# A change to a kernel

A Trainium2 kernel in Tile. Each change is traced through the code before it is run; then its result is given, and at the end why.

## The inputs

From the reference program:

~~~python
kernel_name = 'mk_conv_seq_d4_conv_nhwc64_59bde8'
~~~

The reference program's inputs, by name, type and shape:

~~~text
x: float32 [4, 64, 64, 64]
L0_conv_Wq: float32 [64, 64]
L0_conv_bq: float32 [64]
L0_conv_Wk: float32 [64, 64]
L0_conv_bk: float32 [64]
L0_conv_Wv: float32 [64, 64]
L0_conv_bv: float32 [64]
L0_conv_gamma: float32 [1]
L1_conv_w_theta: float32 [64, 8]
L1_conv_w_phi: float32 [64, 8]
L1_conv_w_g: float32 [64, 32]
L1_conv_w_o: float32 [32, 64]
L1_conv_b_o: float32 [64]
L1_conv_u_theta: float32 [8]
L1_conv_u_phi: float32 [8]
L1_conv_u_g: float32 [32]
L1_conv_u_o: float32 [64]
L1_conv_sigma: float32 []
L2_conv_gn_w: float32 [64]
L2_conv_gn_b: float32 [64]
L2_conv_Wq: float32 [64, 64]
L2_conv_bq: float32 [64]
L2_conv_Wk: float32 [64, 64]
L2_conv_bk: float32 [64]
L2_conv_Wv: float32 [64, 64]
L2_conv_bv: float32 [64]
L2_conv_Wp: float32 [64, 64]
L2_conv_bp: float32 [64]
L3_conv_gamma: float32 [64]
L3_conv_beta: float32 [64]
L3_conv_wq: float32 [64, 64]
L3_conv_bq: float32 [64]
L3_conv_wk: float32 [64, 64]
L3_conv_bk: float32 [64]
L3_conv_wv: float32 [64, 64]
L3_conv_bv: float32 [64]
L3_conv_wp: float32 [64, 64]
L3_conv_bp: float32 [64]
~~~

## The kernel

This version passes the check below. Parts that the changes do not touch are left out, as marked.

~~~python
from contextlib import ExitStack
import concourse.bass as bass
import concourse.tile as tile
from concourse import mybir
from concourse.bass import ds
from concourse.masks import make_identity
FP = mybir.dt.float32
I32 = mybir.dt.int32
AF = mybir.ActivationFunctionType
ALU = mybir.AluOpType
AX = mybir.AxisListType
PSUM = bass.MemoryType.PSUM
SUM_MIN, SUM_MAX = 1e-25, 1e30
def general_path(tc: tile.TileContext, a: dict, out: bass.AP):
    ctx = ExitStack()
    with ctx:
        nc = tc.nc
        x = a["x"]
        B, H, W, C = x.shape
        N = H * W
        P = 128
        NB = N // P
        CH = 1024
        NCH = N // CH
        const = ctx.enter_context(tc.tile_pool(name="const", bufs=1))
        small = ctx.enter_context(tc.tile_pool(name="small", bufs=4))
# ... lines 27 to 30 left out
        p_p = ctx.enter_context(tc.tile_pool(name="p", bufs=9))
        pt_p = ctx.enter_context(tc.tile_pool(name="pt", bufs=3))
        o_p = ctx.enter_context(tc.tile_pool(name="o", bufs=2))
        ps_s = ctx.enter_context(tc.tile_pool(name="ps_s", bufs=2, space=PSUM))
        ps_t = ctx.enter_context(tc.tile_pool(name="ps_t", bufs=2, space=PSUM))
        ps_o = ctx.enter_context(tc.tile_pool(name="ps_o", bufs=2, space=PSUM))
        def s_tile():
            return ps_s.tile([P, CH], FP, tag="s", name="s")
        def t_tile():
            return ps_t.tile([P, 512], FP, tag="t", name="t")
        def o_tile():
            return ps_o.tile([P, 512], FP, tag="o", name="o")
# ... lines 43 to 50 left out
        def ctile(shape, name):
            return const.tile(shape, FP, tag=name, name=name)
        def column(dst, src):
            nc.scalar.dma_start(dst, src.rearrange("(c o) -> c o", o=1))
        def rows(dst, src):
            nc.scalar.dma_start(dst, src.partition_broadcast(dst.shape[0]))
        ident = ctile([P, P], "ident")
        make_identity(nc, ident)
        ones = ctile([C, C], "ones")
# ... lines 60 to 64 left out
        for base, mult in ((0, 1), (C // 8 - 1, -1)):
# ... lines 66 to 70 left out
        def twice(name, src):
            t = ctile([C, 2, C], name)
            for i in range(2):
                nc.scalar.dma_start(t[:, i, :], src)
            return t.rearrange("p i f -> p (i f)")
# ... lines 76 to 80 left out
        wq0, wk0 = twice("wq0", a["L0_conv_Wq"]), twice("wk0", a["L0_conv_Wk"])
        bq0, bk0 = column_twice("bq0", a["L0_conv_bq"]), column_twice("bk0", a["L0_conv_bk"])
        wv0 = ctile([C, C], "wv0")
# ... lines 84 to 90 left out
        gw2, gb2 = ctile([C, C], "gw2"), ctile([C, C], "gb2")
        rows(gw2, a["L2_conv_gn_w"])
        rows(gb2, a["L2_conv_gn_b"])
        bqk2 = ctile([P, 2, C], "bqk2")
        rows(bqk2[:, 0, :], a["L2_conv_bq"])
        rows(bqk2[:, 1, :], a["L2_conv_bk"])
        bv2 = column_twice("bv2", a["L2_conv_bv"])
        bp2 = ctile([C, 1], "bp2")
        column(bp2, a["L2_conv_bp"])
        wq3, wk3 = twice("wq3", a["L3_conv_wq"]), twice("wk3", a["L3_conv_wk"])
        bq3, bk3 = column_twice("bq3", a["L3_conv_bq"]), column_twice("bk3", a["L3_conv_bk"])
        wv3 = ctile([C, C], "wv3")
        nc.scalar.dma_start(wv3, a["L3_conv_wv"])
        bv3 = ctile([P, C], "bv3")
        rows(bv3, a["L3_conv_bv"])
        wp3 = ctile([C + 1, C], "wp3")
        nc.scalar.dma_start(wp3[:C, :], a["L3_conv_wp"])
        nc.scalar.dma_start(wp3[C : C + 1, :], a["L3_conv_bp"].rearrange("(o c) -> o c", o=1))
        g3, b3 = ctile([C, 1], "g3"), ctile([C, 1], "b3")
        column(g3, a["L3_conv_gamma"])
        column(b3, a["L3_conv_beta"])
        wl2 = ctile([C, 4, C], "wl2")
# ... lines 113 to 117 left out
        w2 = ctile([C, 3, C], "w2")
# ... lines 119 to 121 left out
        wqk2 = w2[:, 0:2, :].rearrange("p i f -> p (i f)")
        wv2 = w2[:, 2, :]
        wp2 = ctile([P, C], "wp2")
        nc.vector.tensor_copy(wp2[:C, :], wt[:C, 3, :])
        nc.vector.tensor_copy(wp2[C:, :], wt[:C, 3, :])
        def spectral(n, dsts):
# ... lines 128 to 132 left out
            def col(name):
# ... lines 134 to 161 left out
        D8, D2 = C // 8, C // 2
# ... lines 163 to 171 left out
        def scores(dst, q, blk, k, c, kk, step):
            for i in range(2):
                r = slice(i * step, i * step + kk)
                nc.tensor.matmul(
                    dst[:, ds(i * 512, 512)],
                    q[r, ds(blk * P, P)],
                    k[r, ds(c * CH + i * 512, 512)],
                    start=True, stop=True,
                )
        def project(dst, w, rhs, m, evacuate):
            for c in range(NCH):
                s = s_tile()
                for i in range(2):
                    nc.tensor.matmul(
                        s[:m, ds(i * 512, 512)], w, rhs[:, ds(c * CH + i * 512, 512)],
                        start=True, stop=True,
                    )
                evacuate(c, dst, s)
        def biased(bias):
            def evacuate(c, dst, s):
                if c % 2 == 0:
                    nc.vector.tensor_scalar(dst[:, ds(c * CH, CH)], s, bias, None, ALU.add)
                else:
                    nc.scalar.activation(dst[:, ds(c * CH, CH)], s, AF.Identity, bias=bias)
# ... lines 196 to 204 left out
        def attention(q, k, v, kk, step, nch, d, group, finish):
            units = NB * nch
            st = {}
            nms, os, on = {}, {}, {}
# ... lines 209 to 248 left out
            def combine(blk, o):
# ... lines 250 to 252 left out
                if i == 0:
                    on[g] = o_p.tile([P, group, d], FP, tag=f"on{d}", name="on")
                if nch == 1:
                    total = o[:, 0, :]
                else:
                    least = small.tile([P, 1], FP, tag="least", name="least")
# ... lines 259 to 265 left out
                    total = small.tile([P, d], FP, tag="total", name="total")
                    nc.vector.tensor_reduce(total, ow.rearrange("p c f -> p f c"), AX.X, ALU.add)
                rz = small.tile([P, 1], FP, tag="rz", name="rz")
# ... lines 269 to 282 left out
        def transposed(o, d, name):
# ... lines 284 to 286 left out
            oT = o_p.tile([d, 512], FP, tag=name, name=name)
# ... lines 288 to 293 left out
        def layer0(xin):
            xT = xa("x0")
# ... lines 296 to 305 left out
            acc = [o_tile(), o_tile(), t_tile(), t_tile()]
            LAG = 6
            ps, vs, nms, zs = {}, {}, {}, {}
            for u in range(NB * NCH + LAG):
                if u < NB * NCH:
# ... lines 311 to 320 left out
                    if c == NCH - 1:
                        least = small.tile([P, 1], FP, tag="least", name="least")
# ... lines 323 to 326 left out
                        rz = small.tile([P, 1], FP, tag="rz", name="rz")
# ... lines 328 to 354 left out
        def layer1(x1):
# ... lines 356 to 366 left out
            M = N // 4
# ... lines 368 to 374 left out
            def finish(i, o):
                oT = transposed(o, D2 + 1, "oT1")
                cols = ds(i * 512, 512)
                t = t_tile()
                nc.tensor.matmul(t[:C, :], wo1, oT, start=True, stop=True)
                nc.vector.scalar_tensor_tensor(
                    x2[:, cols], t[:C, :], sigma1, x1[:, cols], ALU.mult, ALU.add
                )
# ... lines 383 to 388 left out
        def layer2(x2):
# ... lines 390 to 414 left out
            xn = xa("xn2").rearrange("p (h c) -> p h c", c=H)
# ... lines 416 to 450 left out
            def finish(g, o):
                for r in range(2):
                    t = t_tile()
                    rr = slice(r * C, (r + 1) * C)
                    nc.tensor.matmul(t[:C, :], wp2[rr, :], o[rr, :, 0:H], start=True, stop=True)
                    nc.vector.scalar_tensor_tensor(
                        x3v[:, r, 8 * g : 8 * g + 8, :], t[:C, :].rearrange("p (t c) -> p t c", c=H), bp2,
                        x2v[:, r, 8 * g : 8 * g + 8, :], ALU.add, ALU.add,
                    )
            attention(q, k, v, H, H, NCH, H + 1, 8, finish)
            return x3
        def layer3(x3, dst):
# ... lines 463 to 484 left out
            def finish(g, o):
                oT = transposed(o, C + 1, "oT3")
                t = t_tile().rearrange("p (i f) -> p i f", f=C)
                for i in range(4):
                    nc.tensor.matmul(t[:, i, :], oT[:, ds(i * P, P)], wp3, start=True, stop=False)
                    nc.tensor.matmul(
                        t[:, i, :], h[:, ds((g * 4 + i) * P, P)], ident[:C, :C], start=False, stop=True
                    )
                y = o_p.tile([P, 4, C], FP, tag="y", name="y")
                nc.vector.tensor_copy(y, t[:, 0:4, :])
                nc.sync.dma_start(dst[:, g * 4 : g * 4 + 4, :], y)
# ... lines 496 to 504 left out
def fast_path(tc: tile.TileContext, a: dict, out: bass.AP, bad):
    nc = tc.nc
    x = a["x"]
    B, H, W, C = x.shape
    N = H * W
    P = 128
    W2 = W // 2
    S = N // 2
    NC = S // 512
    NB = N // P
    D8, D2 = C // 8, C // 2
    MID, END = 0, 1
    ctx = ExitStack()
# ... lines 518 to 529 stand in the diff
    quarter = lambda q: slice(q * 32, q * 32 + 32)
    chunk = lambda c: ds(c * 512, 512)
    wide = lambda j: ds(j * 1024, 1024)
    every = slice(0, P)
    def tokens(ap):
        return ap.rearrange("(k r) (i w) c -> r w k i c", r=4, i=2)
    def load_x(st):
        st["xin"] = t = x_tile("xin").rearrange("p (k i c) -> p k i c", i=2, c=C)
        src = tokens(x[st["b"]])
# ... lines 539 to 541 left out
    def ctile(shape, name):
        return const.tile(shape, FP, tag=name, name=name)
    load = [nc.scalar.dma_start]
    def column(name, src, reps=2):
        t = ctile([P, 1], name)
        n = P // reps
        for i in range(reps):
            load[0](t[i * n : (i + 1) * n, :], src.rearrange("(c o) -> c o", o=1))
        return t
    def rows(dst, src):
        load[0](dst, src.partition_broadcast(dst.shape[0]))
    def diagonal(name, src):
        t = ctile([P, P], name)
        nc.gpsimd.memset(t, 0.0)
        for i in range(2):
            load[0](t[half(i), half(i)], src)
        return t
    def fourfold(name, src):
        t = ctile([P, P], name)
        for i in range(2):
            for j in range(2):
                load[0](t[half(i), half(j)], src)
        return t
    state = [{"b": b} for b in range(B)]
    load_x(state[0])
    ident = ctile([P, P], "ident")
# ... lines 568 to 587 stand in the diff
        n = src.shape[-1]
        t = small.tile([P, W2], FP, tag="newton", name="newton")[:, 0:n]
        nc.gpsimd.tensor_tensor(dst, src, minus_half[:, 0:n], ALU.pow)
        nc.vector.tensor_tensor(t, dst, dst, ALU.mult)
        nc.vector.tensor_tensor(t, t, src, ALU.mult)
        nc.vector.tensor_scalar(t, t, -0.5, 1.5, ALU.mult, ALU.add)
        nc.vector.tensor_tensor(dst, dst, t, ALU.mult)
    now = [0]
    due, before, urgent = {}, {}, []
    back = {"gen": iter(()), "at": None, "credit": 0.0, "tempo": 1.0}
    def background(tempo, *phases):
        def pieces():
            for ph in phases:
                yield from ph
        assert back["at"] is None
        back.update(gen=pieces(), credit=0.0, tempo=tempo)
        back["at"] = next(back["gen"], None)
# ... lines 605 to 615 left out
    def step(first=None):
        back["credit"] = min(back["credit"] + back["tempo"], 2.0)
        for f in before.pop(now[0], ()):
            f()
        if first is not None:
            first()
        work = due.pop(now[0], [])
        for n, f in enumerate(work):
            if n == len(work) // 2:
                advance(MID)
            f()
        if not work:
            advance(MID)
        advance(END)
        now[0] += 1
    def until(st, *names):
        while not all(n in st for n in names):
            yield MID
    def evacuate(on, dst, src, bias=None):
        if on == "DVE":
            if bias is None:
                nc.vector.tensor_copy(dst, src)
            else:
                nc.vector.tensor_scalar(dst, src, bias, None, ALU.add)
        elif bias is None:
            nc.scalar.copy(dst, src)
        else:
            nc.scalar.activation(dst, src, AF.Identity, bias=bias)
    def project_stacked(on, dst, w, rhs, bias=None):
        for j in range(NC // 2):
            yield MID
            s = s_tile()
# ... lines 648 to 663 stand in the diff
            s = s_tile()
            for k in range(8):
                nc.tensor.matmul(s[:, ds(k * P, P)], rhs[:, ds((g * 8 + k) * P, P)], w, start=True, stop=True)
            nc.vector.tensor_tensor(
                v[:, g * 16 : g * 16 + 16, :], s.rearrange("p (k f) -> p k f", f=C),
                bias.unsqueeze(1).to_broadcast([P, 16, C]), ALU.add,
            )
    def before0(on, st):
        xin = st.pop("xin")
        xT = st["x"] = x_tile("xT")
        for g in range(2):
            yield MID
            s = s_tile()
# ... lines 677 to 693 stand in the diff
                zs[m] = small.tile([P, NC], FP, tag="z0", name="z0")
            s = s_tile()
# ... lines 696 to 702 stand in the diff
            nc.scalar.activation(p, s, AF.Exp, accum_out=zs[m][:, c : c + 1])
            if c == NC - 1:
                nc.vector.tensor_reduce(zsum[:, m : m + 1], zs.pop(m), AX.X, ALU.add)
                nc.vector.reciprocal(rz[:, m : m + 1], zsum[:, m : m + 1])
        def scale(t):
            vs = scaled[t] = z_p.tile([P, C], FP, tag="vs", name="vs", bufs=1)
# ... lines 709 to 714 left out
        def add(t, e, n, vs):
            if 0 <= t < pairs:
                m, c = divmod(2 * t + n, NC)
                if m == 0 and e == 0:
                    acc[c] = acc_tile()
                for i in range(2):
                    nc.tensor.matmul(
                        acc[c][half(i), :], vs[half(e), :], ps[2 * t + n][half(e), chunk(i)],
                        start=(m == 0 and e == 0), stop=(m == NB - 1 and e == 1),
                    )
                    yield
        def adds(t, n):
            lower, upper = add(t, 0, n, scaled[t]), add(t - 1, 1, n, scaled[t])
            for row_tile in (lower, upper) * 3:
                next(row_tile, None)
            if n == 1:
                del scaled[t]
                for u in (2 * t - 2, 2 * t - 1):
                    ps.pop(u, None)
        def finish():
# ... lines 735 to 743 stand in the diff
            g = start + t + 3
            before.setdefault(g, []).append(lambda t=t: scale(t))
            due.setdefault(g, []).extend([lambda t=t, n=n: adds(t, n) for n in range(2)])
        due[start + pairs + 3].append(finish)
# ... lines 748 to 754 stand in the diff
        yield from project_stacked(on, th, wth1, x1)
        M = N // 4
        NK = M // P
        rest = x_tile("pg")
        pg, g = rest[:, 0:M], rest[:, M : M + NK * 32].rearrange("p (k f) -> p k f", f=32)
        for c in range(NC):
            yield MID
            s = s_tile()
# ... lines 763 to 779 left out
        ps, accs, zaccs, os = {}, {}, {}, {}
        def scores(j, k):
            ss = [s_tile() for e in range(2)]
            for e in range(2):
                for i in range(2):
                    r = slice((2 * e + i) * 32, (2 * e + i) * 32 + D8)
                    nc.tensor.matmul(ss[e][:, chunk(i)], pg[r, ds(k * P, P)], th[r, chunk(2 * j + e)], start=True, stop=True)
            ps[j, k] = pk = [p_tile() for e in range(2)]
            for e in range(2):
                nc.scalar.activation(pk[e], ss[e], AF.Exp)
# ... lines 790 to 813 stand in the diff
                nc.tensor.matmul(
# ... lines 815 to 856 stand in the diff
            c, j = divmod(u, NB)
            s = s_tile()
# ... lines 859 to 865 stand in the diff
            nc.scalar.activation(p, s, AF.Exp)
            if j == 1:
                zaccs[c] = z_p.tile([P, 1024], FP, tag="zacc", name="zacc")
            if j >= 1:
                nc.vector.tensor_tensor(zaccs[c], ps[u - 1] if j == 1 else zaccs[c], p, ALU.add)
        def then(u):
            c, j = divmod(u, NB)
# ... lines 873 to 875 left out
            for e in range(2):
                for i in range(2):
                    nc.tensor.matmul(
                        accs[c][e][half(i), :], v[half(e), j, :], p[half(e), chunk(i)],
                        start=(j == 0), stop=(j == NB - 1),
                    )
            if j == NB - 1:
                o = os[c] = o_tile("o")
# ... lines 884 to 900 stand in the diff
            due.setdefault(g, []).extend([lambda u=u: then(u) for u in (2 * t, 2 * t + 1)])
        for t in range(pairs):
            step(lambda: (first(2 * t), first(2 * t + 1)))
        return 0
    def before2(on, st):
        x2 = st["x"]
        G = H // 2
        xc, xn = x_tile("xc"), x_tile("xn")
        grouped = lambda ap: ap.rearrange("p (g r) -> p g r", r=S // G)
        small_tile = lambda name: small.tile([P, G], FP, tag=name, name=name)
        halves = [(slice(i * G // 2, (i + 1) * G // 2), wide(i)) for i in range(2)]
        stat, mean = small_tile("stat2"), small_tile("mean2")
        for gs, sl in halves:
            yield MID
            nc.vector.tensor_reduce(stat[:, gs], grouped(x2[:, sl]), AX.X, ALU.add)
        yield MID
        t = s_tile()[:, 0:G]
        nc.tensor.matmul(t, avg2, stat, start=True, stop=True)
# ... lines 919 to 925 stand in the diff
        stat = small_tile("stat2")
        yield MID
        for gs, sl in halves:
            yield MID
            if on == "ACT":
                nc.scalar.activation(xn[:, sl], xc[:, sl], AF.Square)
            else:
                nc.vector.tensor_tensor(xn[:, sl], xc[:, sl], xc[:, sl], ALU.mult)
# ... lines 934 to 942 left out
        nc.vector.tensor_tensor(
            fac, gw2.rearrange("p (g j) -> p g j", j=2), rstd.unsqueeze(2).to_broadcast([P, G, 2]), ALU.mult
        )
        xn = xn.rearrange("p (w h) -> p w h", h=H)
        xcv, fac = xc.rearrange("p (h w) -> p h w", w=W2), fac.rearrange("p g j -> p (g j)")
        for i in range(2):
            hs = slice(i * H // 2, (i + 1) * H // 2)
            yield MID
            nc.vector.tensor_tensor(
# ... lines 952 to 983 stand in the diff
        for g in range(2):
            yield MID
            s = s_tile()
            for i in range(2):
                for e in range(2):
                    nc.tensor.matmul(
# ... lines 990 to 1023 stand in the diff
        col = lambda name: small.tile([P, 1], FP, tag=name, name=name)
        stat = small.tile([P, 2], FP, tag="stat3", name="stat3")
        sums, mean = col("sums3"), col("mean3")
        for i in range(2):
            yield MID
            nc.vector.tensor_reduce(stat[:, i : i + 1], h[:, wide(i)], AX.X, ALU.add)
        yield MID
        nc.vector.tensor_tensor(sums, stat[:, 0:1], stat[:, 1:2], ALU.add)
        t = s_tile()[:, 0:1]
        nc.tensor.matmul(t, avg3, sums, start=True, stop=True)
# ... lines 1034 to 1046 left out
        sums = col("sums3")
        nc.vector.tensor_tensor(sums, stat[:, 0:1], stat[:, 1:2], ALU.add)
        yield MID
        t = s_tile()[:, 0:1]
        nc.tensor.matmul(t, avg3, sums, start=True, stop=True)
        var, fac = col("var3"), col("fac3")
        nc.vector.tensor_scalar(var, t, 1e-3, None, ALU.add)
        inverse_root(fac, var)
        nc.vector.tensor_tensor(fac, fac, g3, ALU.mult)
# ... lines 1056 to 1091 stand in the diff
            out=avg16, in_=avg16, compare_op=ALU.is_ge, fill=0.0, base=base,
            pattern=[[-mult * D8, 16], [0, D8]], channel_multiplier=mult,
        )
    avg3 = ctile([P, 2, 8, D8], "avg3")
    for i in range(2):
        nc.gpsimd.tensor_tensor(avg3[:, i, :, :], avg16[:, 0:8, :], avg16[:, 8:16, :], ALU.add)
    avg3 = avg3.rearrange("p i g j -> p (i g j)")
# ... lines 1099 to 1118 stand in the diff
    w2 = ctile([P, 4, C], "w2")
    wqk2 = w2[:, 0:2, :].rearrange("p i f -> p (i f)")
    wv2, wp2 = w2[:, 2, :], w2[:, 3, :]
    wth1, wpg1 = ctile([P, P], "wth1"), ctile([P, P], "wpg1")
    wo1 = [ctile([P, P], f"wo1_{e}") for e in range(2)]
    for t in (wth1, wpg1, *wo1):
        nc.gpsimd.memset(t, 0.0)
    spectra = (
        ("theta", [(wth1[half(q % 2), q * 32 : q * 32 + D8], half(q % 2), slice(0, D8)) for q in range(4)]),
        ("phi", [(wpg1[:, q * 32 : q * 32 + D8], every, slice(0, D8)) for q in range(4)]),
        ("g", [(wpg1[:, q * 32 + D8 : q * 32 + 2 * D8], every, slice(q * D8, q * D8 + D8)) for q in range(4)]),
        ("o", [(wo1[q // 2][quarter(q), half(q % 2)], quarter(q), slice(0, C)) for q in range(4)]),
    )
    at = 10 * C
    loaded = {}
# ... lines 1134 to 1156 stand in the diff
            inverse_root(dst, t)
            nc.vector.tensor_tensor(dst, dst, t, ALU.mult)
            nc.vector.tensor_scalar(dst, dst, 1e-12, None, ALU.add)
            nc.vector.reciprocal(dst, dst)
        for n, dsts in spectra:
            w, u, s, vb = loaded[n]
            r, d = a["L1_conv_w_" + n].shape
            col = lambda name: small.tile([P, 1], FP, tag=name, name=name)
# ... lines 1165 to 1181 left out
            nc.vector.tensor_reduce(sq, u, AX.X, ALU.add)
            inverse_norm(rn, sq)
            nc.vector.tensor_scalar(u, s, rn, None, ALU.mult)
            nc.vector.tensor_tensor(u, s, u, ALU.mult)
            nc.vector.tensor_reduce(rs, u, AX.X, ALU.add)
            nc.vector.reciprocal(rs, rs)
            if n == "o":
# ... lines 1189 to 1194 stand in the diff
    def alone(*phases):
# ... lines 1196 to 1230 stand in the diff
    free = layer2(s3, free)
    drain()
    background(0.6, before3("ACT", s3))
    free = layer3(s2, free)
    drain()
# ... lines 1236 to 1247 stand in the diff
    nc.tensor.matmul(t[0:1, 0:1], least[:, 0:1], ones[:, 0:1], start=True, stop=True)
    nc.vector.tensor_copy(bad, t[0:1, 0:1])
    ctx.close()
def conv_seq_kernel(tc: tile.TileContext, a: dict, out: bass.AP):
    nc = tc.nc
    with tc.tile_pool(name="flag", bufs=1) as flag:
# ... lines 1254 to 1289 left out
~~~

## The check

Each version is built for the chip and then run in the instruction-level simulator with its race detector on. The run must end, and the outputs must be finite and agree with the reference within bounds. A version can fail by a data race, a semaphore race, a deadlock, NaN or inf, wrong values, a read of memory that it has not written, or a refusal by the build. The simulator fills memory that was never written with NaN and refuses most reads of bytes that still belong to an earlier tile. Tile gives a tile its slot at its first write; tiles of one tag take their slots in the order in which the code first writes them, while other ready work may be reordered; a deadlock over slots is found when the kernel is built.

## Change 1, to the kernel above

~~~diff
--- before.py
+++ after.py
@@ -518,12 +518,11 @@
     ctx.enter_context(tc.manual_schedule())
     pool = lambda name, bufs, **kw: ctx.enter_context(tc.tile_pool(name=name, bufs=bufs, **kw))
     const, small = pool("const", 1), pool("small", 2)
-    x_p, xx_p, p_p, z_p, o_p = pool("x", 10), pool("xx", 3), pool("p", 10), pool("z", 2), pool("o", 2)
+    x_p, p_p, z_p, o_p = pool("x", 16), pool("p", 10), pool("z", 2), pool("o", 2)
     ps_s, ps_a = pool("ps_s", 2, space=PSUM), pool("ps_a", 4, space=PSUM)
     s_tile = lambda: ps_s.tile([P, 1024], FP, tag="s", name="s")
     acc_tile = lambda: ps_a.tile([P, 512], FP, tag="a", name="acc")
     x_tile = lambda name: x_p.tile([P, S], FP, tag="x", name=name)
-    twofold = lambda name: xx_p.tile([P, 2, S], FP, tag="xx", name=name)
     p_tile = lambda: p_p.tile([P, 1024], FP, tag="p", name="p")
     o_tile = lambda name: o_p.tile([P, 512], FP, tag=name, name=name)
     half = lambda i: slice(i * C, (i + 1) * C)
@@ -568,20 +567,46 @@
     make_identity(nc, ident)
     ones = ctile([P, P], "ones")
     nc.gpsimd.memset(ones, 1.0)
-    wq0, wk0, wv0 = fourfold("wq0", a["L0_conv_Wq"]), diagonal("wk0", a["L0_conv_Wk"]), diagonal("wv0", a["L0_conv_Wv"])
-    bq0, bk0 = column("bq0", a["L0_conv_bq"]), column("bk0", a["L0_conv_bk"])
+    def twice(dst, src):
+        for i in range(2):
+            load[0](dst[half(i), :], src)
+    scratch = x_tile("scratch")
+    form = {}
+    def load_form(n, at, wq, wk, bq):
+        w, b = scratch[:, at : at + P].rearrange("p (j f) -> p j f", j=2), scratch[0:C, at + P : at + P + 1]
+        twice(w[:, 0, :], wq)
+        twice(w[:, 1, :], wk)
+        load[0](b, bq.rearrange("(c o) -> c o", o=1))
+        form[n] = w, b, scratch[0:C, at + P + 1 : at + 3 * P + 1].rearrange("p (j f) -> p j f", j=2)
+    def quadratic_form(n, factor):
+        w, b, wT = form[n]
+        t = s_tile()
+        for j in range(2):
+            nc.tensor.transpose(t[0:C, ds(j * P, P)], w[:, j, :], ident)
+        nc.vector.tensor_copy(wT, t[0:C, 0 : 2 * P].rearrange("p (j f) -> p j f", j=2))
+        yield MID
+        t = s_tile()
+        nc.tensor.matmul(t[:, 0:P], wT[:, 0, :], wT[:, 1, :], start=True, stop=True)
+        nc.tensor.matmul(t[:, 512:513], wT[:, 1, :], b, start=True, stop=True)
+        A, col = blocks[n]
+        for i in range(2):
+            nc.vector.tensor_scalar(A[half(i), half(i)], t[half(i), half(i)], factor, None, ALU.mult)
+        nc.vector.tensor_scalar(col, t[:, 512:513], factor, None, ALU.mult)
+    blocks = {n: (ctile([P, P], f"A{n}"), ctile([P, 1], f"b{n}")) for n in (0, 3)}
+    load_form(0, 0, a["L0_conv_Wq"], a["L0_conv_Wk"], a["L0_conv_bq"])
+    wv0 = diagonal("wv0", a["L0_conv_Wv"])
     bv0, gamma0 = ctile([P, C], "bv0"), ctile([P, 1], "gamma0")
     rows(bv0, a["L0_conv_bv"])
     rows(gamma0, a["L0_conv_gamma"])
+    for n in (0, 3):
+        nc.gpsimd.memset(blocks[n][0], 0.0)
+    NCHECK = B * (NB + 2 + 2 * NC * 8)
+    all_z, all_r = ctile([P, NCHECK], "all_z"), ctile([P, NCHECK], "all_r")
     checks = [0]
-    MAXCHECK = 64
-    total_z, total_r = ctile([P, MAXCHECK], "total_z"), ctile([P, MAXCHECK], "total_r")
-    nc.gpsimd.memset(total_z, 0.0)
-    nc.gpsimd.memset(total_r, 0.0)
-    def check_columns():
-        n = checks[0]
-        checks[0] += 1
-        return total_z[:, n : n + 1], total_r[:, n : n + 1]
+    def check_columns(n):
+        i = checks[0]
+        checks[0] += n
+        return all_z[:, i : i + n], all_r[:, i : i + n]
     minus_half = ctile([P, W2], "minus_half")
     nc.gpsimd.memset(minus_half, -0.5)
     def inverse_root(dst, src):
@@ -648,16 +673,11 @@
             for i in range(2):
                 nc.tensor.matmul(s[:, chunk(i)], w, rhs[:, chunk(2 * j + i)], start=True, stop=True)
             evacuate(on, dst[:, wide(j)], s, bias)
-    def project_twice(on, dst, w, rhs, bias):
-        for c in range(NC):
-            yield MID
-            s = s_tile()
-            for i in range(2):
-                for d in range(2):
-                    nc.tensor.matmul(
-                        s[half(d), chunk(i)], w[half(i), half(d)], rhs[half(i), chunk(c)], start=True, stop=True
-                    )
-            evacuate(on, dst[:, :, chunk(c)], s.rearrange("p (i f) -> p i f", i=2), bias)
+    def swapped(name, t):
+        o = x_tile(name)
+        for i in range(2):
+            nc.sync.dma_start(o[half(i), :], t[half(1 - i), :])
+        return o
     def values(v, w, rhs, bias):
         for g in range(2):
             yield MID
@@ -677,17 +697,16 @@
             for i in range(8):
                 nc.tensor.transpose(s[:, ds(i * P, P)], xin[:, g * 8 + i, :, :].rearrange("p i c -> p (i c)"), ident)
             evacuate(on, xT[:, wide(g)], s)
-        st["q"], st["k"] = twofold("q"), x_tile("k")
-        yield from project_twice(on, st["q"], wq0, xT, bq0)
-        yield from project_stacked(on, st["k"], wk0, xT, bk0)
+        q = x_tile("q")
+        yield from project_stacked(on, q, blocks[0][0], xT, blocks[0][1])
+        st["q"] = q, swapped("q_swapped", q)
         st["v"] = x_tile("v").rearrange("p (j f) -> p j f", f=C)
         yield from values(st["v"], wv0, xT, bv0)
     def layer0(st):
-        q, k, v = st.pop("q"), st.pop("k"), st.pop("v")
+        q, k, v = st.pop("q"), st["x"], st.pop("v")
         pairs = NB * NC // 2
         acc, ps, zs, scaled = {}, {}, {}, {}
-        zsum = small.tile([P, NB], FP, tag="zsum", name="zsum")
-        rz = small.tile([P, NB], FP, tag="rz", name="rz")
+        zsum, rz = check_columns(NB)
         def first(u):
             m, c = divmod(u, NC)
             if c == 0:
@@ -696,7 +715,7 @@
             for i in range(2):
                 for e in range(2):
                     nc.tensor.matmul(
-                        s[half(e), chunk(i)], q[half(i), m % 2, ds(m // 2 * P + e * C, C)], k[half(i), chunk(c)],
+                        s[half(e), chunk(i)], q[(m + i) % 2][half(i), ds(m // 2 * P + e * C, C)], k[half(i), chunk(c)],
                         start=True, stop=True,
                     )
             p = ps[u] = p_tile()
@@ -735,9 +754,6 @@
             xT = st["x"]
             for c in range(NC):
                 nc.vector.scalar_tensor_tensor(xT[:, chunk(c)], acc.pop(c), gamma0, xT[:, chunk(c)], ALU.mult, ALU.add)
-            z, r = check_columns()
-            nc.vector.tensor_reduce(z, zsum, AX.X, ALU.add)
-            nc.vector.tensor_reduce(r, rz, AX.X, ALU.add)
             st["done0"] = True
         start = now[0]
         for t in range(pairs + 1):
@@ -748,7 +764,7 @@
         for t in range(pairs):
             step(lambda: (first(2 * t), first(2 * t + 1)))
         return start + pairs + 4
-    def layer1(on, st):
+    def layer1(on, st, bank):
         yield from until(st, "done0")
         x1 = st["x"]
         th = x_tile("th")
@@ -790,24 +806,28 @@
             if k == 1:
                 zaccs[j] = x_tile("zacc1").rearrange("p (e f) -> p e f", e=2)
             if k >= 1:
-                for e, engine in enumerate((nc.vector, nc.gpsimd)):
+                for e in range(2):
                     z = zaccs[j][:, e, :]
-                    engine.tensor_tensor(z, ps[j, 0][e] if k == 1 else z, pk[e], ALU.add)
+                    nc.vector.tensor_tensor(z, ps[j, 0][e] if k == 1 else z, pk[e], ALU.add)
         def add(j, k):
-            if k == 0:
+            if k == (NK - 1 if bank else 0):
+                os[j] = o_tile("o1")
+            if k == 0 and bank:
                 accs[j] = acc_tile()
+            acc = accs[j] if bank else s_tile()[:, 0:512]
             for q in range(4):
                 nc.tensor.matmul(
-                    accs[j][quarter(q), :], g[:, k, :], ps[j, k][q // 2][:, chunk(q % 2)],
-                    start=(k == 0), stop=(k == NK - 1),
+                    acc[quarter(q), :], g[:, k, :], ps[j, k][q // 2][:, chunk(q % 2)],
+                    start=(k == 0 or not bank), stop=(k == NK - 1 or not bank),
                 )
             if k > 0:
                 del ps[j, k]
             if k == 1:
                 del ps[j, 0]
-            if k == NK - 1:
-                os[j] = o_tile("o")
-                nc.scalar.copy(os[j], accs.pop(j))
+            if not bank and k > 0:
+                nc.vector.tensor_tensor(os[j], os[j], acc, ALU.add)
+            elif not bank or k == NK - 1:
+                nc.scalar.copy(os[j], acc)
         def normalise(j):
             z = s_tile()[:, 0:512]
             for q in range(4):
@@ -815,42 +835,49 @@
                     z[quarter(q), :], ones[:, 0:32], zaccs[j][:, q // 2, chunk(q % 2)], start=True, stop=True
                 )
             del zaccs[j]
-            divide(os[j], z)
+            r = o_tile("r")
+            z_column, r_column = check_columns(1)
+            nc.scalar.activation(r, z, AF.Copy, accum_out=z_column)
+            for i in range(4):
+                yield MID
+                nc.vector.reciprocal(r[:, ds(i * P, P)], r[:, ds(i * P, P)])
+            yield MID
+            nc.vector.tensor_tensor(os[j], os[j], r, ALU.mult)
+            nc.scalar.activation(r, r, AF.Copy, accum_out=r_column)
         def last(j):
             s = s_tile()
             for e in range(2):
                 nc.tensor.matmul(s[:, chunk(e)], wo1[e], os[j], start=True, stop=True)
             del os[j]
             nc.vector.scalar_tensor_tensor(x1[:, wide(j)], s, bo1, x1[:, wide(j)], ALU.add, ALU.add)
+        def finish(j):
+            yield MID
+            yield from normalise(j)
+            yield MID
+            yield MID
+            last(j)
+        end = None
         todo = [(j, k) for j in range(2) for k in range(NK)]
-        for n, (j, k) in enumerate(todo):
+        for n in range(len(todo) + 1):
+            if n and not bank:
+                yield MID
+                add(*todo[n - 1])
             yield END
-            scores(j, k)
-            if n:
+            if n < len(todo):
+                scores(*todo[n])
+            if n and bank:
                 add(*todo[n - 1])
-            if j == 1 and k == 0:
+            if n == NK:
+                end = finish(0)
+                next(end)
+            elif end is not None:
                 yield MID
-                normalise(0)
-            if j == 1 and k == 3:
-                yield MID
-                last(0)
-        yield END
-        add(1, NK - 1)
-        yield MID
-        normalise(1)
-        yield MID
-        yield MID
-        last(1)
+                end = end if next(end, None) is not None else None
+        assert end is None
+        yield from finish(1)
         st["done1"] = True
-    def divide(o, z):
-        r = o_p.tile([P, 512], FP, tag="r", name="r", bufs=1)
-        zc, rc = check_columns()
-        nc.scalar.activation(r, z, AF.Copy, accum_out=zc)
-        for i in range(2):
-            nc.vector.reciprocal(r[:, ds(i * 256, 256)], r[:, ds(i * 256, 256)])
-        nc.vector.tensor_tensor(o, o, r, ALU.mult)
-        nc.scalar.activation(r, r, AF.Copy, accum_out=rc)
-    def attention(q, k, v, finish, not_before, name, st):
+    def attention(st, last, not_before, name):
+        q, k, v = st.pop("q"), st.pop("k"), st.pop("v")
         ps, accs, zaccs, os = {}, {}, {}, {}
         pairs = NC * NB // 2
         def first(u):
@@ -859,7 +886,7 @@
             for i in range(2):
                 for e in range(2):
                     nc.tensor.matmul(
-                        s[half(e), chunk(i)], k[half(i), j % 2, ds(j // 2 * P + e * C, C)], q[half(i), chunk(c)],
+                        s[half(e), chunk(i)], k[(j + i) % 2][half(i), ds(j // 2 * P + e * C, C)], q[half(i), chunk(c)],
                         start=True, stop=True,
                     )
             p = ps[u] = p_tile()
@@ -884,17 +911,31 @@
                 acc = accs.pop(c)
                 nc.scalar.copy(o, acc[0])
                 nc.vector.tensor_tensor(o, o, acc[1], ALU.add)
-                urgent.append((now[0] + 2, lambda: normalise(c)))
-                for d, f in enumerate(finish):
-                    urgent.append((now[0] + 5 + 2 * d, lambda f=f: f(c, os)))
+                urgent.append((now[0] + 2, lambda: sums(c)))
+                urgent.append((now[0] + 4, lambda: turn(c)))
+                urgent.append((now[0] + 6, lambda: last(c, os.pop(c))))
                 if c == NC - 1:
-                    urgent.append((now[0] + 5 + 2 * len(finish), lambda: st.update({name: True})))
-        def normalise(c):
+                    urgent.append((now[0] + 6, lambda: st.update({name: True})))
+        def sums(c):
             z = s_tile()[:, 0:512]
             for i in range(2):
                 nc.tensor.matmul(z[half(i), :], ones[:, 0:C], zaccs[c][:, chunk(i)], start=True, stop=True)
             del zaccs[c]
-            divide(os[c], z)
+            os[c] = os[c], o_tile("r")
+            nc.scalar.copy(os[c][1], z)
+        def turn(c):
+            s = s_tile()
+            for n, t in enumerate(os.pop(c)):
+                for i in range(4):
+                    nc.tensor.transpose(s[:, ds((n * 4 + i) * P, P)], t[:, ds(i * P, P)], ident)
+            o, z = s[:, 0:512], s[:, 512:1024].rearrange("p (n f) -> p n f", f=C)[:, :, 0]
+            z_columns, r_columns = check_columns(2 * 4)
+            nc.vector.tensor_copy(z_columns, z)
+            nc.vector.reciprocal(r_columns, z_columns)
+            t = os[c] = o_p.tile([P, 2 * 4, C], FP, tag="turned", name="turned")
+            nc.vector.tensor_tensor(
+                t, o.rearrange("p (n f) -> p n f", f=C), r_columns.unsqueeze(2).to_broadcast([P, 2 * 4, C]), ALU.mult
+            )
         start = now[0]
         for t in range(pairs):
             g = max(start + t + 2, not_before + t // 2)
@@ -919,7 +960,7 @@
         nc.vector.tensor_copy(mean, t)
         for gs, sl in halves:
             yield MID
-            nc.gpsimd.tensor_tensor(
+            nc.vector.tensor_tensor(
                 grouped(xc[:, sl]), grouped(x2[:, sl]), mean[:, gs].unsqueeze(2).to_broadcast([P, G // 2, S // G]),
                 ALU.subtract,
             )
@@ -952,32 +993,23 @@
                 xn[:, :, hs].rearrange("p w h -> p h w"), xcv[:, hs, :],
                 fac[:, hs].unsqueeze(2).to_broadcast([P, H // 2, W2]), ALU.mult,
             )
-        for i in range(2):
-            ws = slice(i * W2 // 2, (i + 1) * W2 // 2)
-            yield MID
-            nc.gpsimd.tensor_tensor(
-                xn[:, ws, :], xn[:, ws, :], gb2.unsqueeze(1).to_broadcast([P, W2 // 2, H]), ALU.add
-            )
-        q, k = st["q"], st["k"] = x_tile("q"), twofold("k")
+        q, k = x_tile("q"), x_tile("k")
         for g in range(W2 // 4):
             yield MID
             s = s_tile().rearrange("p (i w j f) -> p i w j f", i=2, w=4, j=2)
             for w in range(4):
                 for i in range(2):
-                    for d in range(2):
-                        nc.tensor.matmul(
-                            s[half(d), i, w, :, :].rearrange("p j f -> p (j f)"),
-                            xn[half(i), 4 * g + w, :], wqk2[half(i), :], start=True, stop=True,
-                        )
+                    nc.tensor.matmul(
+                        s[half(i), i, w, :, :].rearrange("p j f -> p (j f)"),
+                        xn[half(i), 4 * g + w, :], wqk2[half(i), :], start=True, stop=True,
+                    )
             for i in range(2):
-                nc.vector.tensor_tensor(
-                    q[half(i), ds(g * 256, 256)].rearrange("p (w f) -> p w f", f=C), s[half(i), i, :, 0, :],
-                    bq2[half(i), :].unsqueeze(1).to_broadcast([C, 4, C]), ALU.add,
-                )
-                nc.vector.tensor_tensor(
-                    k[:, i, ds(g * 256, 256)].rearrange("p (w f) -> p w f", f=C), s[:, i, :, 1, :],
-                    bk2.unsqueeze(1).to_broadcast([P, 4, C]), ALU.add,
-                )
+                for j, t in enumerate((q, k)):
+                    nc.vector.tensor_tensor(
+                        t[half(i), ds(g * 256, 256)].rearrange("p (w f) -> p w f", f=C), s[half(i), i, :, j, :],
+                        bqk2[half(i), j, :].unsqueeze(1).to_broadcast([C, 4, C]), ALU.add,
+                    )
+        st["q"], st["k"] = q, (k, swapped("k_swapped", k))
         v = x_tile("v").rearrange("p (t i h) -> p t i h", i=2, h=H)
         st["v"] = v.rearrange("p t i h -> p (t i) h")
         xe = xn.rearrange("p (t e) h -> p e t h", e=2)
@@ -990,34 +1022,28 @@
                         s[half(e), chunk(i)], wv2[half(i), :], xe[half(i), e, 8 * g : 8 * g + 8, :],
                         start=True, stop=True,
                     )
-            evacuate(
-                on, v[:, 8 * g : 8 * g + 8, :, :].rearrange("p t i h -> p i t h"),
-                s.rearrange("p (i t h) -> p i t h", i=2, h=H), bv2,
-            )
+            for i in range(2):
+                nc.vector.tensor_tensor(
+                    v[:, 8 * g : 8 * g + 8, i, :], s[:, chunk(i)].rearrange("p (t h) -> p t h", h=H),
+                    bv2.unsqueeze(1).to_broadcast([P, 8, H]), ALU.add,
+                )
     def layer2(st, not_before):
         view = lambda ap: ap.rearrange("p (h t e) -> p e t h", e=2, h=H)
         xv = view(st["x"])
-        def turn(c, hold):
-            o = hold.pop(c)
-            t = s_tile()[:, 0:512]
-            for i in range(4):
-                nc.tensor.transpose(t[:, ds(i * P, P)], o[:, ds(i * P, P)], ident)
-            hold[c] = oT = o_p.tile([P, 4, 2, H], FP, tag="turned", name="oT")
-            nc.scalar.copy(oT, t.rearrange("p (t i h) -> p t i h", t=4, i=2))
-        def last(c, hold):
-            oT = hold.pop(c)
+        def last(c, t):
+            t = t.rearrange("p (t i) h -> p t i h", i=2)
             s = s_tile()
             for e in range(2):
                 for i in range(2):
                     nc.tensor.matmul(
-                        s[half(i), ds(e * 512, 256)], wp2[half(e), :], oT[half(e), :, i, :], start=True, stop=True
+                        s[half(i), ds(e * 512, 256)], wp2[half(e), :], t[half(e), :, i, :], start=True, stop=True
                     )
             for e in range(2):
                 nc.vector.scalar_tensor_tensor(
                     xv[:, e, 4 * c : 4 * c + 4, :], s[:, ds(e * 512, 256)].rearrange("p (t h) -> p t h", h=H), bp2,
                     xv[:, e, 4 * c : 4 * c + 4, :], ALU.add, ALU.add,
                 )
-        return attention(st.pop("q"), st.pop("k"), st.pop("v"), [turn, last], not_before, "done2", st)
+        return attention(st, last, not_before, "done2")
     def before3(on, st):
         yield from until(st, "done2")
         h = st["x"]
@@ -1056,36 +1082,33 @@
         for i in range(2):
             yield MID
             nc.vector.tensor_scalar(h[:, wide(i)], h[:, wide(i)], fac, b3, ALU.mult, ALU.add)
-        st["q"], st["k"] = x_tile("q"), twofold("k")
-        yield from project_twice(on, st["k"], wk3, h, bk3)
-        yield from project_stacked(on, st["q"], wq3, h, bq3)
+        st["k"] = h, swapped("h_swapped", h)
+        st["q"] = x_tile("q")
+        yield from project_stacked(on, st["q"], blocks[3][0], h, blocks[3][1])
         st["v"] = x_tile("v").rearrange("p (j f) -> p j f", f=C)
         yield from values(st["v"], wv3, h, bv3)
+        hT = st["x"] = x_tile("hT")
+        for g in range(2):
+            yield MID
+            s = s_tile()
+            for i in range(8):
+                nc.tensor.transpose(s[:, ds(i * P, P)], h[:, ds((g * 8 + i) * P, P)], ident)
+            evacuate(on, hT[:, wide(g)], s)
     def layer3(st, not_before):
-        h = st["x"]
+        hT = st.pop("x").rearrange("p (n f) -> p n f", f=C)
         dst = tokens(out[st["b"]])
-        def project(c, hold):
-            o = hold.pop(c)
-            t = s_tile()[:, 0:512]
-            nc.tensor.matmul(t, wp3, o, start=True, stop=True)
-            hold[c] = y = o_tile("turned")
-            nc.vector.scalar_tensor_tensor(y, t, bp3, h[:, chunk(c)], ALU.add, ALU.add)
-        def store(c, hold):
-            y = hold.pop(c)
-            t = s_tile()[:, 0:512]
-            for i in range(4):
-                nc.tensor.transpose(t[:, ds(i * P, P)], y[:, ds(i * P, P)], ident)
-            yT = o_p.tile([P, 4, 2, C], FP, tag="yT", name="yT")
-            nc.scalar.copy(yT, t.rearrange("p (k i c) -> p k i c", k=4, i=2))
+        def last(c, t):
+            nc.vector.tensor_tensor(t, t, hT[:, 8 * c : 8 * c + 8, :], ALU.add)
+            t = t.rearrange("p (k i) c -> p k i c", i=2)
             for r in range(4):
                 for i in range(2):
-                    nc.sync.dma_start(dst[r, :, 4 * c : 4 * c + 4, i, :], yT[r * W2 : (r + 1) * W2, :, i, :])
-        return attention(st.pop("q"), st.pop("k"), st.pop("v"), [project, store], not_before, "done3", st)
+                    nc.sync.dma_start(dst[r, :, 4 * c : 4 * c + 4, i, :], t[r * W2 : (r + 1) * W2, :, i, :])
+        return attention(st, last, not_before, "done3")
     load[0] = nc.sync.dma_start
     avg2 = ctile([P, P], "avg2")
     nc.gpsimd.memset(avg2, 1.0 / (2 * N))
-    scratch = x_tile("scratch")
-    avg16 = scratch[:, 0:P].rearrange("p (g j) -> p g j", j=D8)
+    scratch2 = x_tile("scratch2")
+    avg16 = scratch2[:, 0:P].rearrange("p (g j) -> p g j", j=D8)
     nc.gpsimd.memset(avg16, 1.0 / (D8 * N))
     for base, mult in ((0, 1), (D8 - 1, -1)):
         nc.gpsimd.affine_select(
@@ -1099,20 +1122,23 @@
     sigma1 = ctile([P, 1], "sigma1")
     rows(sigma1, a["L1_conv_sigma"])
     bo1 = column("bo1", a["L1_conv_b_o"])
-    gw2, gb2 = ctile([P, C], "gw2"), ctile([P, C], "gb2")
+    gw2, gb2 = ctile([P, C], "gw2"), column("gb2", a["L2_conv_gn_b"])
     rows(gw2, a["L2_conv_gn_w"])
-    rows(gb2, a["L2_conv_gn_b"])
-    bq2, bk2 = ctile([P, C], "bq2"), ctile([P, C], "bk2")
-    rows(bq2, a["L2_conv_bq"])
-    rows(bk2, a["L2_conv_bk"])
-    bv2, bp2 = column("bv2", a["L2_conv_bv"]), column("bp2", a["L2_conv_bp"])
-    wq3, wk3, wv3 = diagonal("wq3", a["L3_conv_wq"]), fourfold("wk3", a["L3_conv_wk"]), diagonal("wv3", a["L3_conv_wv"])
-    wp3 = diagonal("wp3", a["L3_conv_wp"])
-    bq3, bk3, bp3 = column("bq3", a["L3_conv_bq"]), column("bk3", a["L3_conv_bk"]), column("bp3", a["L3_conv_bp"])
-    bv3 = ctile([P, C], "bv3")
-    rows(bv3, a["L3_conv_bv"])
+    bqk2, bv2 = ctile([P, 2, C], "bqk2"), ctile([P, H], "bv2")
+    rows(bqk2[:, 0, :], a["L2_conv_bq"])
+    rows(bqk2[:, 1, :], a["L2_conv_bk"])
+    rows(bv2, a["L2_conv_gn_b"])
+    bv2c, bp2 = column("bv2c", a["L2_conv_bv"]), column("bp2", a["L2_conv_bp"])
+    load_form(3, 4 * P, a["L3_conv_wq"], a["L3_conv_wk"], a["L3_conv_bq"])
+    wv3, bv3 = ctile([P, P], "wv3"), ctile([P, C], "bv3")
+    nc.gpsimd.memset(wv3, 0.0)
+    wvp = scratch[:, 8 * P : 9 * P].rearrange("p (j f) -> p j f", j=2)
+    twice(wvp[:, 0, :], a["L3_conv_wv"])
+    load[0](wvp[0:C, 1, :], a["L3_conv_wp"])
+    load[0](scratch[0:C, 9 * P : 9 * P + 1], a["L3_conv_bv"].rearrange("(c o) -> c o", o=1))
+    rows(bv3, a["L3_conv_bp"])
     g3, b3 = column("g3", a["L3_conv_gamma"]), column("b3", a["L3_conv_beta"])
-    wl2 = scratch[0:C, P : P + 8 * C].rearrange("p (i j f) -> p i j f", i=4, j=2)
+    wl2 = scratch2[0:C, P : P + 8 * C].rearrange("p (i j f) -> p i j f", i=4, j=2)
     for i, n in enumerate(("Wq", "Wk", "Wv", "Wp")):
         for j in range(2):
             load[0](wl2[:, i, j, :], a["L2_conv_" + n])
@@ -1134,23 +1160,47 @@
     for n, dsts in spectra:
         w_d, u_d = a["L1_conv_w_" + n], a["L1_conv_u_" + n]
         r, d = w_d.shape
-        w, u = scratch[:, at : at + d], scratch[:, at + d : at + 2 * d]
+        w, u = scratch2[:, at : at + d], scratch2[:, at + d : at + 2 * d]
         for i in range(P // r):
             load[0](w[i * r : (i + 1) * r, :], w_d)
         rows(u, u_d)
-        loaded[n] = (w, u, scratch[:, at + 2 * d : at + 3 * d], scratch[:, at + 3 * d : at + 3 * d + P])
+        loaded[n] = (w, u, scratch2[:, at + 2 * d : at + 3 * d], scratch2[:, at + 3 * d : at + 3 * d + P])
         at += 3 * d + P
     assert at <= S
     def constants():
         nc.vector.tensor_tensor(bo1, bo1, sigma1, ALU.mult)
-        for t in (bq2, wq3, bq3):
-            nc.vector.tensor_scalar(t, t, 0.125, None, ALU.mult)
+        nc.vector.tensor_scalar(bqk2[:, 0, :], bqk2[:, 0, :], 0.125, None, ALU.mult)
         yield MID
         wt = s_tile()[:, 0 : 4 * C].rearrange("p (i f) -> p i f", f=C)
         for i in range(4):
             nc.tensor.transpose(wt[:, i, :], wl2[:, i, :, :].rearrange("p j f -> p (j f)"), ident[:C, :C])
         nc.vector.tensor_copy(w2, wt)
         nc.vector.tensor_scalar(w2[:, 0, :], w2[:, 0, :], 0.125, None, ALU.mult)
+        yield MID
+        t = s_tile()
+        nc.tensor.matmul(t[:, 0 : 2 * C], ones[0:C, :], w2[0:C, 0:2, :].rearrange("p j f -> p (j f)"), start=True, stop=True)
+        for d in range(2):
+            nc.tensor.matmul(t[half(d), 512:513], w2[0:C, 2, :], ones[0:C, 0:1], start=True, stop=True)
+        flat = bqk2.rearrange("p j f -> p (j f)")
+        nc.vector.scalar_tensor_tensor(flat, t[:, 0 : 2 * C], gb2, flat, ALU.mult, ALU.add)
+        row_sum = small.tile([P, 1], FP, tag="row_sum", name="row_sum")
+        nc.vector.tensor_copy(row_sum, t[:, 512:513])
+        nc.vector.tensor_scalar(bv2, bv2, row_sum, bv2c, ALU.mult, ALU.add)
+        yield MID
+        yield from quadratic_form(3, 0.125)
+        yield MID
+        wvT, bvb = scratch[0:C, 10 * P : 11 * P], scratch[0:C, 11 * P : 12 * P]
+        t = s_tile()
+        nc.tensor.transpose(t[0:C, 0:P], wvp[:, 0, :], ident)
+        nc.vector.tensor_copy(wvT, t[0:C, 0:P])
+        nc.vector.tensor_scalar(bvb, ones[0:C, :], scratch[0:C, 9 * P : 9 * P + 1], None, ALU.mult)
+        yield MID
+        t = s_tile()
+        nc.tensor.matmul(t[:, 0:C], wvT, wvp[0:C, 1, :], start=True, stop=True)
+        nc.tensor.matmul(t[:, 512 : 512 + C], bvb, wvp[0:C, 1, :], start=True, stop=True)
+        for i in range(2):
+            nc.vector.tensor_copy(wv3[half(i), half(i)], t[half(i), 0:C])
+        nc.vector.tensor_tensor(bv3, bv3, t[:, 512 : 512 + C], ALU.add)
         def inverse_norm(dst, squares):
             t = small.tile([P, 1], FP, tag="squares", name="squares")
             nc.vector.tensor_scalar(t, squares, 1e-37, None, ALU.max)
@@ -1189,6 +1239,8 @@
                 nc.vector.tensor_tensor(rs, rs, sigma1, ALU.mult)
             for dst, part, cols in dsts:
                 nc.vector.tensor_scalar(dst, w[part, cols], rs[part, :], None, ALU.mult)
+    def pause(n):
+        yield from [MID] * n
     def loads(st):
         yield MID
         load_x(st)
@@ -1196,35 +1248,32 @@
         background(1.0, *phases)
         drain()
     s0, s1, s2, s3 = state
-    alone(before0("DVE", s0))
-    background(1.0, constants(), loads(s1), iter([MID] * 6), before0("DVE", s1))
+    alone(quadratic_form(0, 1.0), before0("DVE", s0))
+    background(0.9, constants(), loads(s1), pause(6), before0("DVE", s1), loads(s2))
     layer0(s0)
     drain()
-    while due:
-        step()
-    alone(layer1("ACT", s0))
-    background(0.7, before2("DVE", s0), loads(s2))
+    background(2.0, layer1("DVE", s0, False), before2("DVE", s0))
     free = layer0(s1)
     drain()
-    background(1.1, layer1("ACT", s1), before0("ACT", s2))
+    background(0.3, before0("ACT", s2))
     free = layer2(s0, free)
     drain()
-    background(1.0, before3("DVE", s0), before2("DVE", s1))
+    background(2.0, layer1("DVE", s1, False), before3("DVE", s0))
     free = layer0(s2)
     drain()
-    background(0.8, layer1("ACT", s2))
+    background(0.6, before2("ACT", s1), loads(s3))
     free = layer3(s0, free)
     drain()
-    background(1.0, loads(s3), before2("ACT", s2), before0("ACT", s3))
+    background(0.3, before0("ACT", s3))
     free = layer2(s1, free)
     drain()
-    background(0.6, before3("DVE", s1))
+    background(2.0, layer1("DVE", s2, False), before3("DVE", s1))
     free = layer0(s3)
     drain()
-    background(0.8, layer1("ACT", s3))
+    background(1.5, before2("ACT", s2), layer1("ACT", s3, True))
     free = layer3(s1, free)
     drain()
-    background(0.7, before2("ACT", s3))
+    background(0.6, before2("ACT", s3))
     free = layer2(s2, free)
     drain()
     background(0.6, before3("ACT", s2))
@@ -1236,12 +1285,11 @@
     layer3(s3, free)
     while due or urgent:
         step()
-    assert checks[0] <= MAXCHECK
-    held = small.tile([P, MAXCHECK], FP, tag="held", name="held")
+    assert checks[0] == NCHECK
     least = small.tile([P, 2], FP, tag="least", name="least")
-    for i, (total, bound) in enumerate(((total_z, SUM_MAX), (total_r, 1.0 / SUM_MIN))):
-        nc.vector.tensor_scalar(held, total, bound, None, ALU.is_le)
-        nc.vector.tensor_reduce(least[:, i : i + 1], held, AX.X, ALU.min)
+    for i, (values_seen, bound) in enumerate(((all_z, SUM_MAX), (all_r, 1.0 / SUM_MIN))):
+        nc.vector.tensor_scalar(values_seen, values_seen, bound, None, ALU.is_le)
+        nc.vector.tensor_reduce(least[:, i : i + 1], values_seen, AX.X, ALU.min)
     nc.vector.tensor_tensor(least[:, 0:1], least[:, 0:1], least[:, 1:2], ALU.mult)
     nc.vector.tensor_scalar(least[:, 0:1], least[:, 0:1], -1.0, 1.0, ALU.mult, ALU.add)
     t = s_tile()
~~~

### Trace

1. Hunks in order. Sizes, from C = 64 and NB = N // P: H = W = 64, N = 4096, S = 2048, NC = 4, NB = 32, W2 = 32, B = 4 (`s0, s1, s2, s3`).
- Pools: `xx_p` removed, tag "x" goes from 10 to 16 slots.
- Constants: `scratch` is taken early; `load_form`, `quadratic_form` and `blocks` are new; `all_z` and `all_r` are [P, NCHECK] with no memset.
- `project_twice` is replaced by `swapped`, two SBUF-to-SBUF DMAs.
- `before0` and `layer0`: q = A x + b, k = x, `zsum` and `rz` are check columns.
- `layer1`: new `bank` flag, tag "o1", generator `finish`; `divide` removed.
- `attention`: `sums`, `turn`, `last`; tags "r" and "turned".
- `before2`: `gb2` folded into biases, matmuls write `s[half(i), i, ...]`.
- `before3` and `layer3`: k = h, new `hT`, projection folded into `wv3`.
- `constants()` folds the biases; the schedule is reordered; `assert checks[0] == NCHECK`.

2. Check count. NCHECK = 4·(32 + 2 + 64) = 392. Per batch, `layer0` takes 32, `normalise` takes 1 twice, and `turn` takes 8 for 4 chunks in 2 layers, 64. The sum 98·4 = 392 meets the assert. All 128 partitions of every column are written: `zsum`/`rz` for m = 0..31, the two `accum_out` columns, and `z_columns`/`r_columns`. Dropping the memsets leaves no unwritten column.

3. SBUF per partition. An x tile is 8 KiB and an xx tile 16 KiB, so the old total was 80 + 48 = 128 KiB and the new one is 16·8 = 128 KiB. Tag "r" goes from one 2 KiB slot to two (+2), "o1" adds 4, "yT" drops 4. The check tiles grow from 512 B to 3136 B. Five [P, P] weight tiles go and two come. Net growth is about 3 KiB; the full total cannot be formed from the printed lines.

4. Layer 0 algebra. `w[:, j, :]` is [128, 64], the weight twice; its transpose is [64, 128] at `t[0:C, ds(j * P, P)]`, bank 0. `matmul(t[:, 0:P], wT[:, 0, :], wT[:, 1, :])` gives Wq Wk^T in each 64 × 64 block, and `t[:, 512:513]` in bank 1 gives Wk bq twice. The projection is A^T x + b = Wk(Wq^T x + bq), and its product with x_k is q·(Wk^T x_k). The lost term q·bk depends on the query only. In layer 0 the query is the partition of `s` and the sum runs along keys, so the term cancels. In layer 3 it is constant per column and cancels as well.

5. Does the lost term push exp out of range? It is one dot product with a bias vector, a small shift against bounds of 1e-25 and 1e30. A column outside the bounds sets `bad`; what follows from `bad` stands in left-out lines.

6. Swapped index. The old operand `q[half(i), m % 2]` held token half m % 2 on partitions half(i). New: m = 0, i = 0 gives `q[0][half(0)]`, half 0; m = 0, i = 1 gives swapped[half(1)] = q[half(0)], half 0; m = 31, i = 0 gives swapped[half(0)] = q[half(1)], half 1; m = 31, i = 1 gives `q[0][half(1)]`, half 1. All match, and `(j + i) % 2` in `attention` is the same map. The in-place update of `xT` in `finish` comes at start + pairs + 3, after the last read of k.

7. Scratch ranges. Form 0 uses columns 0..384, form 3 uses 512..896, `wvp` 1024..1151, bv 1152, `wvT` 1280..1407, `bvb` 1408..1535. They are disjoint. `wvp[:, 0, :]` is written on both halves; `wvp[0:C, 1, :]` is read only on 0:C. `blocks[n][0]` is memset in program order before `quadratic_form(0)` runs.

8. Layer 2 fold. The removed add put `gb2[h]` along the free index h. The q matmul has `xn[half(i), w, :]` as stationary, so the output partition is h, and the term is gb[h]·Σ_c wqk2[c, f]. `t[:, 0:2C]` is that column sum, already carrying 0.125 for q, and `gb2` is now a column twice: correct. For v the output partition is the channel and the free index h: rowsum·gb[h] + bv, which `tensor_scalar(bv2, bv2, row_sum, bv2c, mult, add)` forms with `bv2` as rows of gn_b. Both scalars are fp32 in SBUF. k is now written per half from `s[half(i), i]`; row tile i writes bank i only.

9. Layer 3 fold. `wvT.T @ wp` gives Wv Wp on both halves, and `bvb.T @ wp` gives bv Wp in every row, added to bp. Softmax weights sum to one, so the bias passes through. `turn` transposes o into columns 0..511 and r into 512..1023. After the transpose the partition is the token and n = (block, half), so `[:, :, 0]` picks 8 sums. `hT` block 4c + i, viewed with f = C, is n = 8c..8c+7, which `last` reads. Each DVE op takes one PSUM input.

10. `assert end is None`. M = 1024, NK = 8, n = 0..16. `finish(0)` starts at n = 8, after `add(0, 7)` in both modes, and yields 1 + 5 + 2 = 8 times. Call 1 comes at n = 8, calls 2..8 at n = 9..15, and call 9 at n = 16 runs `last(0)` and ends the generator. But MID is 0, and `0 is not None` is true, so `end` is kept until exhaustion. The assert holds.

11. Layer 1 without a bank. Each `add` fills all four quarters of an `s_tile` with start and stop, copies at k = 0 and adds afterwards. `os[0]` lives from n = 1 to 16 and `os[1]` from n = 9: two live tiles in two "o1" slots. `ps[j, 0]` is deleted at `add(j, 1)`, after `scores(j, 1)` read it. Every `s_tile` is consumed before the next yield.

12. Slot pressure, tag "r", two slots. `normalise` holds one for five background pieces; `sums` holds one for two steps. With bank False, layer 1 runs beside `layer0`, which takes no "r" except from pending `urgent` work of the previous attention's last chunk. With bank True beside `layer3(s1)`, at most one of each is live, since chunks are 16 steps apart. Tag "o" is freed at `turn`, +4; "turned" at +6.

13. Tag "x", 16 slots. During `layer0(s1)`: s1 holds x, q, swapped q, v (4), s2 xin (1), s0 x (1), layer 1 th, pg and two zacc1 (4), `before2` xc, xn, q, k, swapped k, v (6). Layer 1's tiles are last read before `before2` starts, so the peak is about 12. During `layer3(s1)`: h, swapped h, q, v, hT (5), s2 x plus 6 (7, then 5), s3 x (1), layer 1 (4): at most 15. Under the manual schedule, slot reuse order stands in code not printed.

14. Tag "p", 10 slots. Layer 0 keeps pairs t−4..t alive, up to 10 tiles by `g = start + t + 3` and the pop of 2t−2, 2t−1. At step n: `first` writes pair n, and `adds(n−3, 1)` frees pair n−4. So pairs n−4..n, 10 tiles, are live after `first`. Layer 1 now runs in the background here: `scores` at END, when pairs n−3..n hold 8 slots, takes 2, making 10. The next step's `first` needs 2 more before `add` at MID or `adds` release anything. The exp writing that p tile waits for a slot freed by later PE matmuls. PE runs the two `first` matmul groups, which need s slots whose readers are earlier, then `adds(·, 0)`, the background `add`, which needs an s slot held by the stalled exp. The s ring has 2 slots, both held by `first`. The earliest release is the first tile of pair n−3, by `adds(n-2, 0)`, ahead of the MID `add` on PE; its second tile waits for `adds(n-2, 1)`, behind that `add`.

15. Does `add` land between `scores` and the next `first`? `yield END`, `scores`, `yield MID`, `add`: at tempo 2.0, MID runs `add`, END runs `scores`, and the next `add` waits for the following step's MID. Whether `advance(END)` also runs a MID piece, and what lines 709 to 714 do, is left out. If it does not, 12 tiles are wanted from 10 slots, and a cycle of exps, slots and PE work may close.

16. Weighing. The algebra, ranges and asserts close. The "p" count is the open fault: layer 0 alone fills all 10 slots, and layer 1 now overlaps it with a PE `add` that needs an s slot. The forecast is a slot deadlock found at build.

Verdict before the run: it deadlocks (chance of passing: 33 in 100).

### Result

The version deadlocked.

~~~text
DeadlockException: Deadlock detected!
Tile b3_105 (needed by I-388, InstTensorScalarPtr from kernel.py::594) is waiting for a slot of tag 'b3' (without tag= or offset=, a tile's tag is its name) of pool 'const' (bufs=1); all of that tag's slots are held by b3_171.
Tile s_429 (needed by I-430, InstMatmult from kernel.py::717) is waiting for a slot of tag 's' (without tag= or offset=, a tile's tag is its name) of pool 'ps_s' (bufs=2); all of that tag's slots are held by s_383, s_417.
If the tiles on a line above must be live at the same time, raise bufs= for their tag or give some of them another tag.
  line 1334, in kernel: with _tile.TileContext(nc) as tc:
~~~

## Trying a fix

`b3_105` is the [P, 1] tile that the new `blocks` makes as `f"b{n}"` for n = 3; `b3_171` is beta from `column("b3", ...)`. `ctile` uses the name as tag, and `const` has one slot. Beta's DMA writes first and holds it until `before3`. I-388, likely the `col` write of `quadratic_form(3, 0.125)`, waits; DVE work behind it stalls, so `s_383` and `s_417` keep the ring from `s_429`. The `f"b{n}"` line set this off; distinct tags cure it.

Step 14's shortage is also real: after a layer 0 step 8 "p" tiles live. `scores(j, 1)` needs two more while `ps[j, 0]` holds two; its stalled exps hold both `s` slots, blocking `first`. Bankless layer 1 therefore needs other storage: an x tile holds both halves.

~~~diff
--- before.py
+++ after.py
@@ -593,5 +593,5 @@
             nc.vector.tensor_scalar(A[half(i), half(i)], t[half(i), half(i)], factor, None, ALU.mult)
         nc.vector.tensor_scalar(col, t[:, 512:513], factor, None, ALU.mult)
-    blocks = {n: (ctile([P, P], f"A{n}"), ctile([P, 1], f"b{n}")) for n in (0, 3)}
+    blocks = {n: (ctile([P, P], f"form_A{n}"), ctile([P, 1], f"form_b{n}")) for n in (0, 3)}
     load_form(0, 0, a["L0_conv_Wq"], a["L0_conv_Wk"], a["L0_conv_bq"])
     wv0 = diagonal("wv0", a["L0_conv_Wv"])
@@ -801,5 +801,10 @@
                     r = slice((2 * e + i) * 32, (2 * e + i) * 32 + D8)
                     nc.tensor.matmul(ss[e][:, chunk(i)], pg[r, ds(k * P, P)], th[r, chunk(2 * j + e)], start=True, stop=True)
-            ps[j, k] = pk = [p_tile() for e in range(2)]
+            if bank:
+                pk = [p_tile() for e in range(2)]
+            else:
+                pair = x_tile("p1")
+                pk = [pair[:, wide(e)] for e in range(2)]
+            ps[j, k] = pk
             for e in range(2):
                 nc.scalar.activation(pk[e], ss[e], AF.Exp)
~~~

Each constant now has its own slot, so the `b3` wait cannot arise. Beside layer 0, layer 1 takes no "p" tile, leaving the 10 that layer 0 itself reaches. The x tag then carries about 4 for the running batch, 2 or 3 waiting inputs, 4 for layer 1 and up to 3 exp pairs: about 14 of 16. No pool grows beyond one column. Risks are space in SBUF, left-out x tiles, and a numerical fault that the early deadlock hid. Chance of passing: 64 in 100.

The patched version passed the check.

The run confirms that the patched version passes the check; it was not run on a chip. Separate tags cure the `b3` wait and give up nothing. No run tested the `x_tile("p1")` hunk alone. "Step 14's shortage is also real" is unproven: no message reports it, and it rests on the left-out `advance`. That hunk spends slots of tag "x" in place of "p" in layer 1 without a bank.

## Why change 1 failed

The rule comes from the code and the message: tiles that are live together need separate tags or more `bufs`. `ctile` passes `tag=name` to `const`, which is `pool("const", 1)`, so two equal names share one slot. The waiting write sits in `constants()` beside `layer0(s0)`, and every `before3` lies behind it and also reads both tiles, so the slot could not come free. In the original kernel the beta column was the only "b3" printed for that pool.

On a chip. The build stops while the instructions are being ordered, so no program exists and nothing reaches a chip.

The trace in hindsight. The deadlock was forecast from a wrong cause: step 16 blamed tag "p", while the message names tag 'b3'; no step compared the new `ctile` names with the old ones. Steps 14 and 15 rested on the left-out `advance`, and the message does not report their shortage of 12 tiles for 10 slots. The patched version avoids that shortage as well as the shared tag, so its pass does not show whether the rename alone would do. Step 5 also rested on left-out lines. Step 3's net growth of about 3 KiB leaves out that `zsum`, `rz` and `held` leave the pool `small`, 1 KiB over its two slots each; by the printed lines it is nearer 2 KiB.

To carry over. When a change allocates tiles under generated names in a pool with `bufs=1` where the tag is the name, expand each name and compare it with every other tag of that pool; two tiles that must be live together under one tag deadlock.
